# A change to a kernel

A Trainium2 kernel in raw Bass. Each change is traced through the code before it is run; then its result is given, and at the end why.

## The inputs

The reference program's inputs, by name, type and shape:

~~~text
L0_attn_hidden_states: float32 [4, 512, 512]
L0_attn_Wq: float32 [512, 2048]
L0_attn_Wk: float32 [512, 2048]
L0_attn_Wv: float32 [512, 2048]
L0_attn_Wo: float32 [2048, 512]
L0_attn_bo: float32 [512]
L0_ffn_gate_w: float32 [8, 512]
L0_ffn_gate_proj_w: float32 [8, 256, 512]
L0_ffn_up_proj_w: float32 [8, 256, 512]
L0_ffn_down_proj_w: float32 [8, 512, 256]
L0_c: float32 [4, 512]
L0_wmod: float32 [512, 3072]
L1_attn_W_in: float32 [1024, 512]
L1_attn_W_out: float32 [512, 1024]
L1_attn_A_theta: float32 [2, 512, 16]
L1_attn_B_real: float32 [2, 512, 16]
L1_attn_B_imag: float32 [2, 512, 16]
L1_attn_C_real: float32 [2, 512, 16]
L1_attn_C_imag: float32 [2, 512, 16]
L1_attn_norm_w: float32 [512]
L1_ffn_w_gate: float32 [512, 2048]
L1_ffn_w_up: float32 [512, 2048]
L1_ffn_w_down: float32 [2048, 512]
L1_c: float32 [4, 512]
L1_wmod: float32 [512, 3072]
~~~

## The kernel

This version passes the check below. Parts that the changes do not touch are left out, as marked.

~~~python
import math
from contextlib import ExitStack
import concourse.bass as bass
from concourse import mybir
F32 = mybir.dt.float32
F32R = mybir.dt.float32r
BF16 = mybir.dt.bfloat16
I32 = mybir.dt.int32
U32 = mybir.dt.uint32
ALU = mybir.AluOpType
ACT = mybir.ActivationFunctionType
AX_X = mybir.AxisListType.X
P = 128
NB = 4
S = 512
H = 512
NT = S // P
NC = H // P
GA = 8
GE = 8
# ... lines 21 to 27 left out
HI, LO = 0, 1
# ... lines 29 to 42 left out
ROW_LOADS = {"A": -32 * (GA - 1), "D": 32}
CAP = NB * S
MT = P
# ... lines 46 to 52 stand in the diff
NS = 8
SPARE = NY * P
ZW = ZERO_ROWS // P * HP // 8
# ... lines 56 to 94 left out
BACK = [("ln", 2, 0, h) for h in range(2)]
def plan_ring():
    at, n = {("ln", 0, 0, 0): 0, ("ln", 0, 0, 1): 2}, 4
# ... lines 98 to 123 left out
RING = plan_ring()
# ... lines 125 to 159 left out
def build(nc, x_in, wa, wbe, wdn, winout, coef, cT, wmod0, wmod1, gwT, bo, norm_w, out, rows_d_):
# ... lines 161 to 164 left out
    with ExitStack() as ctx:
        def sb(name, shape, dt=F32):
            return ctx.enter_context(nc.sbuf_tensor(name, shape, dt))
        def sem(name):
            return ctx.enter_context(nc.semaphore(name))
# ... lines 170 to 175 left out
        ident = sb("ident", [P, P])
        modc = sb("modc", [P, 4, 2, NC, NB])
        scT = sb("scT", [P, 2, NC, NB])
        cTs = sb("cTs", [P, 2, NC, NB])
        kcoef = sb("kcoef", [P, 8])
        gcol = sb("gcol", [P, NC, NB])
        st6 = sb("st6", [P, NT, 6])
        mv = sb("mv", [P, NT, 2])
        ve = sb("ve", [P, NT])
        tiny = sb("tiny", [P, 1])
        na = sb("na", [P, NT])
        rstd = sb("rstd", [P, NT])
        nmean = sb("nmean", [P, NT])
        pos = sb("pos", [P, 2, NB * NT], I32)
        idc = sb("idc", [P, NB * NT + NY, 2], I32)
        upper = sb("upper", [P, P])
        ones = sb("ones", [P, P])
# ... lines 193 to 198 stand in the diff
            for maker in makers:
                with ExitStack() as part:
                    outs.append(maker(lambda name, shape, dt=F32: part.enter_context(
                        nc.sbuf_tensor(name, shape, dt))))
            return outs
# ... lines 204 to 210 stand in the diff
            return a("before_WB", [P, 10240]), a("WB", [P, 3, 2, 3072], F32R)
        def second(maker):
# ... lines 213 to 225 left out
        (hT, hF, (hg, hts, sgs, pps, at, tab, sm), (_, mst), (_, WB), (W1a, W2, _, W1b), (_, xw), (_, mw, prow), (_, x0),
# ... lines 227 to 255 left out
        M = M_[:, :].rearrange("p (s c n) -> p s c n", s=2, c=NC)
# ... lines 257 to 264 left out
        def scratch(at_, *shape):
            size = math.prod(shape)
            v = stage[:, 1, at_:at_ + size]
            if len(shape) == 2:
                v = v.rearrange("p (a b) -> p a b", a=shape[0])
            elif len(shape) == 3:
                v = v.rearrange("p (a b c) -> p a b c", a=shape[0], b=shape[1])
            return v
        pmask, base, desc = scratch(0, NT + 1, 8), scratch(40, 8), scratch(48, 8)
        vv, mm, rden = scratch(56, 2, NT), scratch(64, NT), scratch(68, NT)
        rk, prod, posf = scratch(80, NT, 8), scratch(112, 2, NT, 8), scratch(176, 2, NT)
        cnt, tl, endv = scratch(184, 8), scratch(192, 8), scratch(200, 8)
        th, si, alt = scratch(208, 16), scratch(224, TABW), scratch(264, 8)
        ev, sv, pv = scratch(272, TABW), scratch(312, TABW), scratch(352, TABW)
# ... lines 279 to 284 stand in the diff
                return hb[b][:, :, 3:3 + H]
            if k >= 2 and (b % 2 == 0 or (k, b) == (3, 3)):
# ... lines 287 to 295 left out
        bank = [ctx.enter_context(nc.psum_tensor(f"bank{i}", [P, 512], F32)) for i in range(8)]
        TAIL = bank[2:4]
        NN = [(5, 4), (7, 6)]
        RT = [TAIL[RING[("rt", 0)] % 2][:, 0:NT * 8]] + [bank[0][:, b * 64:b * 64 + NT * 8] for b in range(1, NB)]
        PF = [TAIL[RING[("pf", 0)] % 2][:, 0:(NT + 1) * 8]] + [bank[1][:, b * 64:b * 64 + (NT + 1) * 8] for b in range(1, NB)]
        KV = bank[4:6]
        YB = [6, 0, 5, 1, 7]
        MB = bank[4:8]
# ... lines 304 to 333 left out
        ring_read = sem("ring_read")
# ... lines 335 to 367 left out
        pf_full = sem("b_prefixes_full")
        pf_in = sem("b_masks_counted")
# ... lines 370 to 375 stand in the diff
        th_hi = sem("b_rows_hi")
        th_lo = sem("b_rows_lo")
# ... lines 378 to 393 left out
        m_scaled = sem("m_scaled")
        m_full = sem("m_full")
        m_hi = sem("m_hi")
        m_lo = sem("m_lo")
# ... lines 398 to 418 left out
        def _(sp):
# ... lines 420 to 452 left out
            def zero_rows(g, b):
                sp.wait_ge(zero_ready, 1)
                dst = hs_d[bass.ds(((g - 1) * NB + b) * ZERO_ROWS, ZERO_ROWS), :]
                sp.dma_start(dst.rearrange("(p r) n -> p (r n)", p=P).rearrange("p (k m) -> p k m", k=8),
                             bor[:, 0:ZW].unsqueeze(1).to_broadcast([P, 8, ZW])).then_inc(zero_done, 16)
# ... lines 458 to 469 left out
            def begin_sum(b):
                if b == 0:
                    sp.dma_start(u_d[0:SPARE, :].rearrange("(k p) n -> p k n", p=P),
                                 bor[:, :].unsqueeze(1).to_broadcast([P, NY, H])).then_inc(ud_stored, 16)
# ... lines 474 to 476 left out
            def load_expert(e):
# ... lines 478 to 480 left out
                elif e == 1:
                    sp.wait_ge(ring_full, RING[("tail", *LAST_A)] + NT)
                    sp.wait_ge(sc_done[1], 16 * 2 * NT)
                    sp.wait_ge(w_all, 16)
                elif e == 2:
                    sp.wait_ge(w_all, 16 * e)
                    sp.wait_ge(m_full, NC)
# ... lines 488 to 560 left out
            def slots():
                sp.wait_ge(tab_ready, 1)
# ... lines 563 to 613 left out
        def _(pe):
# ... lines 615 to 622 left out
            def ring_slot(n, par):
                if not (isinstance(n, int) and n < 2):
                    pe.wait_ge(ring_read, n - 1)
                return TAIL[par]
            def par_of(stage, g, b, t):
                base = RING[("tail", stage, g if isinstance(g, int) else 1, b)]
# ... lines 629 to 641 left out
            def ln_part(ln, i):
# ... lines 643 to 649 left out
                if t == 0:
                    pe.wait_ge(ring_read, n if k == 2 or b == 0 else n - 1)
# ... lines 652 to 654 left out
            def need_h(k, b):
                pe.wait_ge(ring_read if k == 1 else ring_done, ln_end(k, b))
# ... lines 657 to 705 left out
            def mod_products(g, b, place):
                for i, use in mod_uses(g, b, place):
# ... lines 708 to 710 left out
                    else:
                        pe.wait_ge(ring_read, RING[("mod", i, "row")] + 1)
# ... lines 713 to 718 left out
            def pro():
# ... lines 720 to 722 left out
                for part in (SA, CA):
                    pe.wait_ge(wm_loaded[part], 16)
                    mod_product(bank[part], wm[:, part, :], 0).then_inc(mrow_full, 1)
                for part in (SA, CA):
                    pe.wait_ge(mrow_copied, part + 1)
                    mod_columns(bank[6 + part], prow[:, part, :]).then_inc(col_full, 1)
# ... lines 729 to 751 left out
            def step_a(g, b):
# ... lines 753 to 815 left out
                for pair in range(2):
                    if pair == 1 and not (first and b == 0):
                        pe.wait_ge(n_out, s * 2)
                    for i, (wl, wr) in enumerate(((HI, HI), (HI, LO), (LO, HI))):
                        for head in range(2):
                            q = slice(head * HD, (head + 1) * HD)
                            last = pe.matmul(bank[NN[pair][head]][:, :], kvb[q, wl, pair, :], qt[q, wr, pair, :],
                                             start=i == 0, stop=i == 2)
                    last.then_inc(nn_full, 1)
            def matrix_part(i, m, start=False, stop=False):
                last = pe.matmul(MB[m][:, :], mst[:, i, m * P:(m + 1) * P], mst[:, i, 512:1024], start=start, stop=stop)
                if stop:
                    last.then_inc(m_full, 1)
            def matrix_even(first, last):
                for k in range(first, last):
                    if k == 0:
# ... lines 832 to 842 stand in the diff
                    if i == 2 * NC:
                        matrix_even(0, 5)
# ... lines 845 to 852 left out
                ln_transposes((1, 3), 1)
                prefix(2)
# ... lines 855 to 870 stand in the diff
                held[i] = pe.value_load(tab[0:1, TAB_BUF, i:i + 1], min_val=0, max_val=2)
                pe.wait_ge(th_lo, i + 1)
# ... lines 873 to 878 left out
                for c in range(NC):
                    last = mm3(bank[i % 2][:, :], lambda s, c=c: hts[:, i % 2, s, c, :], lambda s, c=c: w(s, c),
# ... lines 881 to 885 left out
                last.then_inc(gu_full, 1)
            def act_transpose(i):
# ... lines 888 to 897 stand in the diff
                if i >= 2:
                    pe.wait_ge(y_evac, i - 1)
                else:
                    pe.wait_ge(m_lo, 3 + i)
                def w(s, k):
                    return WB[:, bass.ds(held[i], 1), s, 2048 + k * H:2048 + (k + 1) * H].rearrange("p a n -> p (a n)")
                for k in range(2):
                    last = mm3(bank[6 + i % 2][:, :], lambda s, k=k: at[:, i % 2, s, k, :], lambda s, k=k: w(s, k),
                               k == 0, k == 1)
                last.then_inc(dn_full, 1)
            def slots():
                pe.wait_ge(tab_ready, 1)
# ... lines 910 to 915 stand in the diff
                        down(i - 1)
                act_transpose(SLOTS - 1)
# ... lines 918 to 921 left out
            def step_c(b):
                if b == 0:
                    pe.wait_ge(m_lo, 4)
                    pe.wait_ge(y_evac, SLOTS)
                pe.wait_ge(dg_lo, NC * (b + 1))
                for t in range(NT):
                    n = NT * b + t
                    y, o = bank[YB[n % 5]], TAIL[t % 2]
                    if n >= 5:
                        pe.wait_ge(y_read, n - 4)
                    if n < 2:
                        pe.wait_ge(ring_read, ln_at(2, 0, 2 + n) + 1)
# ... lines 934 to 993 left out
        def _(act):
            def load_row(stage_, g, b):
# ... lines 996 to 998 left out
                if stage_ == "A":
                    if b >= 2:
                        act.wait_ge(ring_read, RING[("tail", "A", GA - 1, b - 2)] + NT)
                elif isinstance(g, int) and g == 0 and b < 2:
                    act.wait_ge(ring_read, RING[("tail", "A", GA - 1, b + 2)] + NT)
                elif b >= 2:
                    act.wait_ge(ring_read, ring_at(stage_, g, b - 2) + NT)
                elif isinstance(g, int):
                    act.wait_ge(ring_read, RING[("tail", stage_, g - 1, b + 2)] + NT)
                else:
                    act.wait_ge(ring_read, g * (NB * NT) + (RING[("tail", stage_, 1, b + 2)] - 2 * NB * NT + NT))
                act.dma_start(row[:, b % 2, :], rows_d[kind, b, :].partition_broadcast(P)) \
                    .then_inc(row_full[b % 2], 16)
            def wsplit(count, j, dst):
                act.wait_ge(stage_full[j % 2], count)
                act.activation(dst, stage[:, j % 2, :], ACT.Copy).then_inc(split_hi, 1)
# ... lines 1015 to 1027 left out
            def ln_out(ln, half):
# ... lines 1029 to 1036 left out
                if n0 > 0:
                    act.wait_ge(ring_read, n0)
                for i in range(2):
                    ln_out_chunk(ln, 2 * half + i)
            def ln_out_chunk(ln, c):
# ... lines 1042 to 1044 left out
                if k == 1:
                    act.activation(hF[:, c, b * S:(b + 1) * S], TAIL[n % 2][:, :], ACT.Identity,
                                   scale=modc[:, 1, 1, c, b:b + 1], bias=modc[:, 1, 0, c, b:b + 1]) \
                        .then_inc(ring_read, 1)
# ... lines 1049 to 1051 left out
                act.activation(tmp[:, n % 2, :], ln_bank(n)[:, :], ACT.Identity,
                               scale=modc[:, k, 1, c, b:b + 1], bias=modc[:, k, 0, c, b:b + 1]) \
                    .then_inc(ring_read, 1)
                act.wait_ge(ring_read, n + 1)
# ... lines 1056 to 1068 left out
            def rows_out(b, half):
                n0 = RING[("hb", b, half)]
                act.wait_ge(ring_read, n0)
                for i in range(2):
                    act.wait_ge(ring_full, n0 + i + 1)
                    act.activation(xn_of(1, b)[:, 2 * half + i, :], TAIL[(n0 + i) % 2][:, :], ACT.Copy) \
                        .then_inc(ring_read, 1)
# ... lines 1076 to 1093 left out
                load_x(3)
            def matrix_scale(part):
                act.wait_ge(m_loaded[part], 16 * 4)
# ... lines 1097 to 1106 stand in the diff
            def num_out(s, pair):
                act.wait_ge(nn_full, s * 2 + (pair + 1))
                top, low = (bank[i] for i in NN[pair])
                act.activation(rr[0:HD, pair, :], top[HD:P, :], ACT.Identity, bias=tiny[0:HD, :])
                act.activation(rr[HD:P, pair, :], low[0:HD, :], ACT.Identity, bias=tiny[HD:P, :])
                act.activation(num[0:HD, pair, :], top[0:HD, :], ACT.Copy)
                act.activation(num[HD:P, pair, :], low[HD:P, :], ACT.Copy).then_inc(n_out, 1)
            def step_a(g, b):
# ... lines 1115 to 1154 left out
                for pair in range(2):
# ... lines 1156 to 1158 left out
                    act.activation(qt[:, HI, pair, :], bank[pair][:, :], ACT.Relu).then_inc(pj_hi, 1)
                    if pair == 0 and b == 3 and last:
                        rows_out(0, 1)
                    if pair == 0:
# ... lines 1163 to 1165 left out
                        for i in range(2):
                            act.activation(kvs[:, i, :], KV[i][:, VW:2 * VW], ACT.Copy).then_inc(kv_part, 1)
# ... lines 1168 to 1208 left out
                rows_out(3, 1)
            def slots():
                def rows_hi(i):
# ... lines 1212 to 1218 stand in the diff
                    if i >= 2:
                        act.wait_ge(s_p, i - 1)
                    act.activation(sgs[:, i % 2, :].rearrange("p (k n) -> p k n", k=2),
                                   bank[i % 2][:, :].rearrange("p (k u n) -> p k u n", k=2, u=2)[:, :, 0, :], ACT.Silu) \
                        .then_inc(s_silu, 1)
                def act_hi(i):
# ... lines 1225 to 1231 stand in the diff
                        act.wait_ge(th_full, i - 2)
# ... lines 1233 to 1245 stand in the diff
                        act_hi(i - 1)
                    if i + 1 < SLOTS:
# ... lines 1248 to 1252 left out
            def back():
# ... lines 1254 to 1257 left out
                for b in range(NB):
                    for c in range(NC):
                        act.activation(dg[:, b, HI, c, :], ident[:, :], ACT.Copy, scale=gcol[:, c, b:b + 1]) \
# ... lines 1261 to 1295 left out
            def step_d(g, b):
# ... lines 1297 to 1307 left out
                for r in range(4):
# ... lines 1309 to 1319 left out
                    act.activation(hh[:, r, :], bank[r % 2][:, :], ACT.Silu).then_inc(d_silu, 1)
# ... lines 1321 to 1345 left out
                for r in range(4):
                    act.wait_ge(d_sp, s * NSP + (NSP - 3 + r))
                    act.activation(act_rows(g, b, r, HI), hh[:, r, :], ACT.Copy).then_inc(d_hi, 1)
            walk(act, pro, step_a, front, slots, back, step_c, step_d, lambda: None)
        @block.vector
        def _(dve):
# ... lines 1352 to 1355 left out
            def seq(ins, which):
                chain[which] += 1
                link(ins, {"ln": ln_chain, "p": pchain, "rt": rt_chain}[which], chain[which])
            def take(n, par, after_act=False):
                if after_act:
                    dve.wait_ge(ring_read, n)
# ... lines 1362 to 1405 left out
                seq(dve.tensor_scalar(base, iota8[:, :], float(CAP), None, ALU.mult), "rt")
                seq(dve.tensor_scalar(desc, iota8[:, :], -1.0, 8.0, ALU.mult, ALU.add), "rt")
# ... lines 1408 to 1411 left out
                    seq(dve.tensor_scalar(si[0:1, size:size + more], si[0:1, 0:more], float(size), None, ALU.add), "rt")
                    size += more
                seq(dve.tensor_scalar(th[0:1, :], si[0:1, 0:16], float(MT), None, ALU.mult), "rt")
# ... lines 1415 to 1419 left out
            def logits(b):
                copy = RT[b].rearrange("p (t e) -> p t e", t=NT)
                if b == 0:
                    n = RING[("rt", 0)]
                    dve.wait_ge(ring_read, n)
                    dve.wait_ge(ring_full, n + 1)
                    dve.tensor_copy(lg[:, :, :], copy).then_inc(ring_read, 1)
                    dve.wait_ge(ring_read, n + 1)
                else:
                    dve.wait_ge(rt_full, b)
                    seq(dve.tensor_copy(lg[:, :, :], copy), "rt")
                seq(dve.tensor_reduce(m4[:, 0, :], lg[:, :, :], AX_X, ALU.max), "rt")
                dve.tensor_tensor(lg[:, :, :], lg[:, :, :], m4[:, 0, :].unsqueeze(2).to_broadcast([P, NT, 8]),
                                  ALU.subtract).then_inc(rt_sub, 1)
            def choice(b):
                def wide(v):
                    return v.unsqueeze(2).to_broadcast([P, NT, 8])
                tt = dve.tensor_tensor
# ... lines 1438 to 1443 left out
                seq(dve.tensor_reduce(m4[:, 0, :], pe8[:, :, :], AX_X, ALU.add), "rt")
# ... lines 1445 to 1447 left out
                    seq(dve.tensor_reduce(vv[:, k, :], pe8[:, :, :], AX_X, ALU.max), "rt")
                    seq(tt(c8[:, :, :], pe8[:, :, :], wide(vv[:, k, :]), ALU.is_ge), "rt")
                    seq(tt(c8[:, :, :], c8[:, :, :], low, ALU.mult), "rt")
                    seq(dve.tensor_reduce(mm, c8[:, :, :], AX_X, ALU.max), "rt")
# ... lines 1452 to 1455 left out
                tt(pmask[:, 0:NT, :], sel[:, 0, :, :], sel[:, 1, :, :], ALU.add).then_inc(pf_in, 1)
                seq(tt(rden, vv[:, 0, :], vv[:, 1, :], ALU.add), "rt")
                seq(dve.reciprocal(rden, rden), "rt")
                seq(tt(hb[b][:, :, 0:HP:HP - 1].rearrange("p t k -> p k t"), vv, rden.unsqueeze(1).to_broadcast([P, 2, NT]), ALU.mult), "rt")
            def positions(b):
                n = RING[("pf", 0)]
                if b == 0:
                    dve.wait_ge(ring_read, n)
                dve.wait_ge(*((ring_full, n + 1) if b == 0 else (pf_full, b)))
                seq(dve.tensor_tensor(rk, PF[b][:, 0:NT * 8].rearrange("p (t e) -> p t e", t=NT),
                                      base.unsqueeze(1).to_broadcast([P, NT, 8]), ALU.add), "rt")
                total = dve.tensor_tensor(base, base, PF[b][:, NT * 8:(NT + 1) * 8], ALU.add)
                if b == 0:
                    total.then_inc(ring_read, 1)
                    dve.wait_ge(ring_read, n + 1)
                else:
                    seq(total, "rt")
                for k in range(2):
                    seq(dve.tensor_tensor(prod[:, k, :, :], sel[:, k, :, :], rk, ALU.mult), "rt")
                seq(dve.tensor_reduce(posf, prod, AX_X, ALU.add), "rt")
# ... lines 1476 to 1484 stand in the diff
                seq(tt(one(cmp), one(cnt).unsqueeze(2).to_broadcast([1, GE, 16]),
                       one(th).unsqueeze(1).to_broadcast([1, GE, 16]), ALU.is_gt), "rt")
                seq(dve.tensor_reduce(one(tl), one(cmp), AX_X, ALU.add), "rt")
                seq(tt(one(tri), one(tri), one(tl).unsqueeze(1).to_broadcast([1, GE, GE]), ALU.mult), "rt")
                seq(dve.tensor_reduce(one(endv), one(tri), AX_X, ALU.add), "rt")
                wide = [1, TABW, GE - 1]
# ... lines 1491 to 1505 stand in the diff
            def pro():
                for e in range(8):
                    dve.memset(iota8[:, e:e + 1], float(e))
                dve.memset(tiny[:, :], 1e-30)
                dve.memset(vt[:, :, HI, :, P:VW].bitcast(F32), 1.0)
                dve.memset(vt[:, :, LO, :, P:VW].bitcast(F32), 0.0).then_inc(aconst, 1)
# ... lines 1512 to 1514 left out
                for part in (SA, CA):
                    dve.wait_ge(mrow_full, part + 1)
                    dve.tensor_copy(prow[:, part, :], bank[part][0:NB, :]).then_inc(mrow_copied, 1)
                for part in (SA, CA):
                    dve.wait_ge(col_full, part + 1)
                    dve.tensor_scalar(modc[:, 0, part, :, :],
                                      bank[6 + part][:, 0:16].rearrange("p (c b) -> p c b", c=NC),
                                      float(part), None, ALU.add).then_inc(col_done, 1)
                first_split(0)
                first_split(1)
                for c in range(NC):
                    dve.wait_ge(h_hi, c + 1)
                    dve.tensor_tensor(hT[:, LO, c, 0:S], tmp[:, c % 2, :], hT[:, HI, c, 0:S].bitcast(F32),
                                      ALU.subtract).then_inc(ring_done, 1)
# ... lines 1529 to 1543 left out
            def mod_evac(g, b, place):
                for i, use in mod_uses(g, b, place):
                    n = RING[("mod", i, use)]
                    if use == "col":
                        take(n, n % 2, True)
                        dve.tensor_copy(tmp[:, n % 2, 0:16], TAIL[n % 2][:, 0:16]).then_inc(ring_read, 1)
# ... lines 1550 to 1553 left out
                    dve.wait_ge(ring_read, n)
                    dve.wait_ge(ring_full, n + 1)
                    dve.tensor_copy(mod_row[i], TAIL[n % 2][0:NB, :]).then_inc(ring_read, 1)
# ... lines 1557 to 1563 left out
            def tail_evac(stage_, g, b, t):
# ... lines 1565 to 1573 left out
                if ts == "A" and not (isinstance(tg, int) and tg == GA - 1):
                    if t == 0:
                        dve.wait_ge(ring_read, n0)
                    dve.wait_ge(ring_full, n0 + (t + 1))
                    if isinstance(tg, int) and tg == 0 and tb < NB - 1:
                        if t == 0 and tb == 0:
                            dve.wait_ge(bo_loaded, 16)
                        dve.tensor_tensor(xt, TAIL[par][:, :], bor[:, :], ALU.add).then_inc(ring_read, 1)
# ... lines 1582 to 1584 left out
                    dve.tensor_tensor(xt, TAIL[par][:, :], xt, ALU.add).then_inc(ring_read, 1)
# ... lines 1586 to 1589 left out
                if ts == "A":
                    link(dve.tensor_tensor(tmp[:, par, :], TAIL[par][:, :], xt, ALU.add), sum_done, tb * NT + t + 1)
                    dve.tensor_tensor(tmp[:, par, :], tmp[:, par, :], row[:, tb % 2, :], ALU.mult) \
                        .then_inc(ring_read, 1)
                else:
                    dve.tensor_tensor(tmp[:, par, :], TAIL[par][:, :], row[:, tb % 2, :], ALU.mult) \
                        .then_inc(ring_read, 1)
# ... lines 1597 to 1609 left out
            def out_lo(s, pair):
                dve.wait_ge(o_hi, s * 2 + (pair - 1))
                dve.tensor_tensor(ot[:, LO, pair, :], num[:, pair, :], ot[:, HI, pair, :].bitcast(F32),
                                  ALU.subtract).then_inc(o_lo, 1)
            def step_a(g, b):
# ... lines 1615 to 1618 left out
                for t in range(NT):
# ... lines 1620 to 1622 left out
                    dve.tensor_tensor(vt[:, t % 2, LO, :, 0:P],
                                      bank[t % 2][:, 256:512].rearrange("p (a n) -> p a n", a=2),
                                      vt[:, t % 2, HI, :, 0:P].bitcast(F32), ALU.subtract).then_inc(pj_lo, 1)
# ... lines 1626 to 1650 left out
                for pair in range(2):
                    dve.wait_ge(pj_hi, s * 6 + (5 + pair))
                    dve.scalar_tensor_tensor(out=qt[:, LO, pair, :], in0=bank[pair][:, :], scalar=0.0,
                                             in1=qt[:, HI, pair, :].bitcast(F32), op0=ALU.max,
                                             op1=ALU.subtract).then_inc(pj_lo, 1)
# ... lines 1656 to 1677 left out
            def front():
# ... lines 1679 to 1690 left out
                logits(2)
                stats((1, 3), range(NT))
                choice(2)
# ... lines 1694 to 1706 stand in the diff
                    if i >= 2:
                        dve.wait_ge(ta_full, i - 1)
                    dve.tensor_tensor(pps[:, i % 2, :].rearrange("p (k n) -> p k n", k=2),
                                      sgs[:, i % 2, :].rearrange("p (k n) -> p k n", k=2),
                                      bank[i % 2][:, :].rearrange("p (k u n) -> p k u n", k=2, u=2)[:, :, 1, :],
# ... lines 1712 to 1718 stand in the diff
                    if i >= NS:
                        dve.wait_ge(us_done[i % NY], added(i - NS))
                    dve.tensor_tensor(sm[:, i % NS, 0:1], hg[:, i % 3, 0:1], hg[:, i % 3, HP - 1:HP], ALU.add)
                    dve.tensor_tensor(sm[:, i % NS, 1:3].bitcast(I32), hg[:, i % 3, 1:3].bitcast(I32),
                                      idc[:, NB * NT + i % NY, :], ALU.max).then_inc(sm_done, 1)
                def weighted(i):
# ... lines 1725 to 1727 left out
                        dve.wait_ge(us_done[i % NY], added(i - NY))
                    dve.scalar_tensor_tensor(out=yt[:, i % NY, :], in0=bank[6 + i % 2][:, :], scalar=sm[:, i % NS, 0:1],
# ... lines 1730 to 1735 stand in the diff
                    if i + 1 < SLOTS:
                        rows_lo(i + 1)
                        tokens(i + 1)
# ... lines 1739 to 1743 left out
            def diagonals():
                for b in range(NB):
                    for c in range(NC):
                        dve.wait_ge(dg_hi, b * NC + c + 1)
                        dve.scalar_tensor_tensor(out=dg[:, b, LO, c, :], in0=ident[:, :], scalar=gcol[:, c, b:b + 1],
                                                 in1=dg[:, b, HI, c, :].bitcast(F32), op0=ALU.mult,
                                                 op1=ALU.subtract).then_inc(dg_lo, 1)
# ... lines 1751 to 1763 left out
            def c_scales(*whats):
# ... lines 1765 to 1775 left out
                seq(dve.tensor_scalar(r.bitcast(I32), v.bitcast(I32), -0.5, MAGIC, ALU.mult, ALU.add), "ln")
                for _ in range(3):
                    seq(dve.tensor_tensor(a_, v, r, ALU.mult), "ln")
                    seq(dve.scalar_tensor_tensor(out=a_, in0=a_, scalar=-0.5, in1=r, op0=ALU.mult, op1=ALU.mult), "ln")
                    seq(dve.scalar_tensor_tensor(out=r, in0=a_, scalar=1.5, in1=r, op0=ALU.add, op1=ALU.mult), "ln")
# ... lines 1781 to 1791 stand in the diff
                c_scales((2, 0))
                c_stats(2, 1)
# ... lines 1794 to 1798 left out
            def normed(b, tiles):
                dve.wait_ge(crow_full, 16 * (b + 1))
                col = column(("y", b))
                for t in tiles:
                    n = NT * b + t
                    dve.scalar_tensor_tensor(out=yn[:, t, :], in0=bank[YB[n % 5]][:, :],
# ... lines 1805 to 1830 left out
            def step_d(g, b):
# ... lines 1832 to 1845 left out
                tt = dve.tensor_tensor
# ... lines 1847 to 1853 left out
                for r in range(4):
                    dve.wait_ge(du_full, s * 4 + (r + 1))
                    dve.wait_ge(d_silu, s * 4 + (r + 1))
                    dve.tensor_tensor(hh[:, r, :], hh[:, r, :], bank[4 + r % 2][:, :], ALU.mult).then_inc(d_h, 1)
# ... lines 1858 to 1889 left out
                def last_lo(r):
                    dve.wait_ge(d_hi, s * 4 + (r + 1))
                    dve.tensor_tensor(act_rows(g, b, r, LO), hh[:, r, :], act_rows(g, b, r, HI).bitcast(F32),
                                      ALU.subtract).then_inc(d_lo, 1)
# ... lines 1894 to 1904 left out
            def epi():
                for t in range(NT):
# ... lines 1907 to 1909 left out
                    dve.wait_ge(ring_read, n0 + t + 1)
# ... lines 1911 to 1914 left out
        def _(pool):
# ... lines 1916 to 1922 left out
            def split_a(g, j):
                w, at = ((W1a, 0), (W1a, 1024), (W1b, 0), (W1b, 2048))[j]
# ... lines 1925 to 1928 left out
            def split_d(g, j):
                n = split_d_at(g, j)
                if j < 4:
                    w, at = (W1a, W1a, W1b, W1b)[j], (j % 2) * 2048
                    wsplit(n, j, w[:, at + 1024:at + 2048], w[:, at:at + 1024])
                else:
                    at = (j - 4) * 1024
                    wsplit(n, j, W2[:, 2048 + at:2048 + at + 1024], W2[:, at:at + 1024])
            def passed(n, count=1):
                pool.wait_ge(ring_done, n)
                pool.wait_ge(ring_read, n + count)
# ... lines 1940 to 1942 left out
            def ln_out(ln, half):
# ... lines 1944 to 1946 left out
                for i in range(2):
# ... lines 1948 to 1954 left out
                    lo_part(hT[:, LO, c, hs], tmp[:, n % 2, :], hT[:, HI, c, hs]).then_inc(ring_done, 1)
            def add_tail(tail, n0):
                ts, tg, tb = tail
                key = RING[("tail", ts, tg if isinstance(tg, int) else 1, tb)]
                for t in range(NT):
                    if ts == "A" and not (isinstance(tg, int) and tg == GA - 1):
                        pool.wait_ge(ring_done, n0 + t)
                        pool.wait_ge(ring_read, n0 + (t + 1))
                        pool.tensor_tensor(mark[:, 2:3], mark[:, 0:1], mark[:, 1:2], ALU.add).then_inc(ring_done, 1)
                        continue
                    pool.wait_ge(ring_read, n0 + t + 1)
# ... lines 1966 to 1976 left out
            def pro():
                pool.memset(ident[:, :], 0.0).then_inc(zeroed, 1)
# ... lines 1979 to 1983 left out
                pool.iota(idc[:, 0:last, 0], pattern=[[P, last]], base=SPARE, channel_multiplier=1).then_inc(id_ready, 1)
                pool.iota(idc[:, 0:last, 1], pattern=[[1, NB], [0, NT]], base=R_GB0 * NB, channel_multiplier=0) \
                    .then_inc(id_ready, 1)
                pool.iota(idc[:, last:last + NY, 0], pattern=[[P, NY]], base=0, channel_multiplier=1).then_inc(id_ready, 1)
                pool.iota(idc[:, last:last + NY, 1], pattern=[[0, NY]], base=0, channel_multiplier=0).then_inc(id_ready, 1)
# ... lines 1989 to 2007 left out
            def mod_out(g, b, place):
                for i, use in mod_uses(g, b, place):
                    n = RING[("mod", i, use)]
                    layer, part = MOD_PARTS[i]
                    pool.wait_ge(ring_read, n + 1)
                    if use == "col":
                        k, sc = 2 * layer + COL_KIND[layer, part] // 2, COL_KIND[layer, part] % 2
                        pool.tensor_scalar(modc[:, k, sc, :, :],
                                           tmp[:, n % 2, 0:16].rearrange("p (c b) -> p c b", c=NC),
                                           float(sc), None, ALU.add).then_inc(ring_done, 1)
# ... lines 2018 to 2034 left out
            def scatter(b):
# ... lines 2036 to 2039 left out
                for t in range(NT):
                    for k in range(2):
                        n = b * NT + t
                        pool.indirect_dma_start(out=places[:, :],
                                                out_offset=bass.IndirectOffsetOnAxis(ap=pos[:, k, n:n + 1], axis=0),
                                                in_=hb[b][:, t, k:k + HP - 1], in_offset=None).then_inc(sc_done[b], 16)
# ... lines 2046 to 2079 left out
            def front():
# ... lines 2081 to 2086 left out
                passed_rows(2)
                ln_out((1, 3), 0)
                ln_out((1, 3), 1)
                scatter(2)
                passed_rows(3)
                scatter(3)
            def slots():
                gates = rows_d.rearrange("k b n -> (k b) n")
                def gather_gates(i):
                    pool.wait_ge(sm_done, i + 1)
                    if i >= NY:
                        pool.wait_ge(y_evac, i - NY + 1)
                    pool.indirect_dma_start(out=gbt[:, i % NY, :], out_offset=None, in_=gates[:, :],
                                            in_offset=bass.IndirectOffsetOnAxis(
                                                ap=sm[:, i % NS, 2:3].bitcast(I32), axis=0)).then_inc(gb_full[i % NY], 16)
                def add_out(i):
                    if i > NY:
                        first = pool.value_load(tab[0:1, TAB_FIRST, i:i + 1], min_val=0, max_val=16)
# ... lines 2105 to 2110 left out
                    pool.indirect_dma_start(out=u_d[:, :],
                                            out_offset=bass.IndirectOffsetOnAxis(
                                                ap=sm[:, i % NS, 1:2].bitcast(I32), axis=0),
# ... lines 2114 to 2134 left out
            def ln_chunk(ln, c):
# ... lines 2136 to 2139 left out
                lo_part(hT[:, LO, c, hs], tmp[:, n % 2, :], hT[:, HI, c, hs]).then_inc(ring_done, 1)
# ... lines 2141 to 2147 left out
            def step_d(g, b):
# ... lines 2149 to 2168 left out
                for r in range(4):
# ... lines 2170 to 2172 left out
                    lo_part(act_rows(g, b, r, LO), hh[:, r, :], act_rows(g, b, r, HI)).then_inc(d_lo, 1)
# ... lines 2174 to 2218 left out
~~~

## The check

Each version is built for the chip and then run in the instruction-level simulator with its race detector on. The run must end, and the outputs must be finite and agree with the reference within bounds. A version can fail by a data race, a semaphore race, a deadlock, NaN or inf, wrong values, a read of memory that it has not written, or a refusal by the build. The simulator fills memory that was never written with NaN and refuses most reads of bytes that still belong to an earlier tile.

## Change 1, to the kernel above

~~~diff
--- before.py
+++ after.py
@@ -46,7 +46,8 @@
 SLOTS = (2 * NB * S + GE * (MT - 1)) // MT
 HS_ROWS = GE * CAP + NB * S
 ZERO_ROWS = HS_ROWS // (4 * (GA - 2))
-TAB_ROW, TAB_W, TAB_BUF, TAB_END, TAB_FIRST = range(5)
+TAB_ROW, TAB_W, TAB_BUF, TAB_END, TAB_FIRST, TAB_LAST = range(6)
+EARLY = 3
 TABW = 40
 HP = H + 4
 NY = 4
@@ -193,6 +194,7 @@
         iota8 = sb("iota8", [P, 8])
         gwr = sb("gwr", [P, NC, 8])
         m4 = sb("m4", [P, 2, NT])
+        passed_on = sb("passed_on", [1, EARLY])
         mark = sb("mark", [1, len(MOD_PARTS)])
         def shared(makers):
             outs = []
@@ -204,7 +206,7 @@
         def over_hT(a):
             return (a("hg", [P, 3, HP]), a("hts", [P, 2, 2, NC, MT], F32R), a("sgs", [P, 2, 256]),
                     a("pps", [P, 2, 256]), a("at", [P, 2, 2, 2, MT], F32R),
-                    a("tab", [1, 5, TABW], I32), a("sm", [P, NS, 4]))
+                    a("tab", [1, 6, TABW], I32), a("sm", [P, NS, 4]))
         def over_lo(a):
             return a("before_mst", [P, 8192]), a("mst", [P, 8, 1024])
         def over_both(a):
@@ -279,6 +281,8 @@
         tri = scratch(392, 8, 8)
         gate_, gp = scratch(456, TABW, 7), scratch(736, TABW, 7)
         cmp = scratch(736, 8, 16)
+        whole, step_ = scratch(72, 8), scratch(1016, 8)
+        srow, left, gl = scratch(80, TABW), scratch(120, EARLY), scratch(124, EARLY, 7)
         lg, pe8, c8, sel = scratch(456, NT, 8), scratch(488, NT, 8), scratch(520, NT, 8), scratch(552, 2, NT, 8)
         def xn_of(k, b):
             if k == 1:
@@ -370,6 +374,8 @@
         pos_done = sem("b_positions_done")
         sc_done = [sem(f"b_rows_scattered{b}") for b in range(NB)]
         tab_ready = sem("b_slot_table_ready")
+        tab_rows = sem("b_slot_rows_known")
+        rows_there = sem("b_first_slot_rows_scattered")
         w_all = sem("b_expert_loaded")
         hg_full = [sem(f"b_slot_rows_loaded{i}") for i in range(3)]
         th_full = sem("b_rows_transposed")
@@ -832,11 +838,11 @@
                         pe.wait_ge(n_out, 2 * NB * GA)
                         pe.wait_ge(m_scaled, 4)
                     matrix_part(2 * (k // NC), k % NC, start=k < NC)
-            def matrix_odd():
-                pe.wait_ge(m_scaled, 8)
-                for m in range(NC):
-                    for i in range(1, 8, 2):
-                        matrix_part(i, m, stop=i == 7)
+            def matrix_odd(first, last):
+                if first == 0:
+                    pe.wait_ge(m_scaled, 8)
+                for k in range(first, last):
+                    matrix_part(2 * (k % NC) + 1, k // NC, stop=k % NC == NC - 1)
             def front():
                 router(1)
                 for i in range(NT * NC):
@@ -855,16 +861,16 @@
                 router(3)
                 rows_back(3)
                 prefix(3)
-                matrix_odd()
+                matrix_odd(0, 14)
             held = {}
             def rows_transpose(i):
                 pe.wait_ge(hg_full[i % 3], 16 * (i // 3 + 1))
                 if i > 0:
                     pe.wait_ge(th_lo, i)
                 else:
-                    pe.wait_ge(m_lo, 1)
+                    pe.wait_ge(ring_read, RING[BACK[0]])
                 for c in range(NC):
-                    last = pe.transpose(bank[4][:, c * MT:(c + 1) * MT], hg[:, i % 3, 3 + c * P:3 + (c + 1) * P], ident[:, :])
+                    last = pe.transpose(bank[2][:, c * MT:(c + 1) * MT], hg[:, i % 3, 3 + c * P:3 + (c + 1) * P], ident[:, :])
                 last.then_inc(th_full, 1)
             def gate_up(i):
                 need = pe.value_load(tab[0:1, TAB_W, i:i + 1], min_val=16, max_val=16 * GE)
@@ -888,10 +894,8 @@
                 pe.wait_ge(s_p, i + 1)
                 if i > 0:
                     pe.wait_ge(at_lo, i)
-                else:
-                    pe.wait_ge(m_lo, 2)
                 for k in range(2):
-                    last = pe.transpose(bank[5][:, k * MT:(k + 1) * MT], pps[:, i % 2, k * P:(k + 1) * P], ident[:, :])
+                    last = pe.transpose(bank[3][:, k * MT:(k + 1) * MT], pps[:, i % 2, k * P:(k + 1) * P], ident[:, :])
                 last.then_inc(ta_full, 1)
             def down(i):
                 pe.wait_ge(at_lo, i + 1)
@@ -910,6 +914,7 @@
                 pe.wait_ge(n_out, 2 * NB * GA)
                 pe.wait_ge(pj_lo, 6 * NB * GA)
                 rows_transpose(0)
+                matrix_odd(14, 16)
                 for i in range(SLOTS):
                     gate_up(i)
                     if i >= 1:
@@ -1097,10 +1102,9 @@
                 for i in range(part, 8, 2):
                     act.activation(mst[:, i, 512:1024], mst[:, i, 512:1024], ACT.Copy, scale=kcoef[:, i:i + 1]) \
                         .then_inc(m_scaled, 1)
-            def matrix_hi():
-                for m in range(NC):
-                    act.wait_ge(m_full, m + 1)
-                    act.activation(M[:, HI, m, :], MB[m][:, :], ACT.Copy).then_inc(m_hi, 1)
+            def matrix_hi(m):
+                act.wait_ge(m_full, m + 1)
+                act.activation(M[:, HI, m, :], MB[m][:, :], ACT.Copy).then_inc(m_hi, 1)
             def out_hi(s, pair):
                 act.wait_ge(o_num, s * 2 + (pair - 1))
                 act.activation(ot[:, HI, pair, :], num[:, pair, :], ACT.Copy).then_inc(o_hi, 1)
@@ -1212,7 +1216,7 @@
                     act.wait_ge(th_full, i + 1)
                     if i >= 2:
                         act.wait_ge(gu_full, i - 1)
-                    act.activation(hts[:, i % 2, HI, :, :], bank[4][:, :].rearrange("p (c n) -> p c n", c=NC), ACT.Copy) \
+                    act.activation(hts[:, i % 2, HI, :, :], bank[2][:, :].rearrange("p (c n) -> p c n", c=NC), ACT.Copy) \
                         .then_inc(th_hi, 1)
                 def silu(i):
                     act.wait_ge(gu_full, i + 1)
@@ -1225,7 +1229,7 @@
                     act.wait_ge(ta_full, i + 1)
                     if i >= 2:
                         act.wait_ge(dn_full, i - 1)
-                    act.activation(at[:, i % 2, HI, :, :], bank[5][:, 0:2 * MT].rearrange("p (k n) -> p k n", k=2), ACT.Copy) \
+                    act.activation(at[:, i % 2, HI, :, :], bank[3][:, 0:2 * MT].rearrange("p (k n) -> p k n", k=2), ACT.Copy) \
                         .then_inc(at_hi, 1)
                 def rows_load(i):
                     if i >= 3:
@@ -1233,13 +1237,19 @@
                         act.wait_ge(sm_done, i - 2)
                     at_ = act.value_load(tab[0:1, TAB_ROW, i:i + 1], min_val=0, max_val=HS_ROWS - MT)
                     act.dma_start(hg[:, i % 3, :], hs_d[bass.ds(at_, MT), :]).then_inc(hg_full[i % 3], 16)
-                act.wait_ge(tab_ready, 1)
-                for b in range(NB):
+                act.wait_ge(tab_rows, 1)
+                for b in range(NB - 1):
                     act.wait_ge(sc_done[b], 16 * 2 * NT)
-                for i in range(3):
+                for i in range(EARLY):
+                    last_rows = act.value_load(tab[0:1, TAB_LAST, i:i + 1], min_val=16, max_val=16 * 2 * NT)
+                    act.wait_ge(sc_done[NB - 1], last_rows)
+                    act.activation(passed_on[0:1, i:i + 1], tiny[0:1, 0:1], ACT.Copy).then_inc(rows_there, 1)
+                    act.wait_ge(rows_there, i + 1)
                     rows_load(i)
-                matrix_hi()
                 rows_hi(0)
+                for m in range(NC):
+                    matrix_hi(m)
+                act.wait_ge(sc_done[NB - 1], 16 * 2 * NT)
                 rows_load(3)
                 for i in range(SLOTS):
                     if i >= 1:
@@ -1476,9 +1486,16 @@
                 dve.tensor_scalar(pos[:, 0, b * NT:(b + 1) * NT], posf[:, 0, :], float(HP), None, ALU.mult)
                 dve.tensor_scalar(pos[:, 1, b * NT:(b + 1) * NT], posf[:, 1, :], float(HP), 1.0, ALU.mult, ALU.add) \
                     .then_inc(pos_done, 1)
+            def one(v):
+                return v[0:1]
+            def whole_tiles():
+                seq(dve.scalar_tensor_tensor(out=one(cnt), in0=iota8[0:1, :], scalar=-float(CAP), in1=one(base),
+                                             op0=ALU.mult, op1=ALU.add), "rt")
+                seq(dve.tensor_tensor(one(cmp), one(cnt).unsqueeze(2).to_broadcast([1, GE, 16]),
+                                      one(th).unsqueeze(1).to_broadcast([1, GE, 16]), ALU.is_ge), "rt")
+                seq(dve.tensor_reduce(one(whole), one(cmp), AX_X, ALU.add), "rt")
+                seq(dve.tensor_tensor(step_[0:1, 0:GE - 1], whole[0:1, 1:GE], whole[0:1, 0:GE - 1], ALU.subtract), "rt")
             def slot_table():
-                def one(v):
-                    return v[0:1]
                 tt = dve.tensor_tensor
                 seq(dve.scalar_tensor_tensor(out=one(cnt), in0=iota8[0:1, :], scalar=-float(CAP), in1=one(base),
                                              op0=ALU.mult, op1=ALU.add), "rt")
@@ -1491,15 +1508,23 @@
                 seq(tt(one(gate_), one(si).unsqueeze(2).to_broadcast(wide),
                        endv[0:1, 0:GE - 1].unsqueeze(1).to_broadcast(wide), ALU.is_ge), "rt")
                 seq(dve.tensor_reduce(one(ev), one(gate_), AX_X, ALU.add), "rt")
-                for weight, total in ((tl, sv), (alt, pv)):
-                    seq(tt(one(gp), one(gate_), weight[0:1, 0:GE - 1].unsqueeze(1).to_broadcast(wide), ALU.mult), "rt")
-                    seq(dve.tensor_reduce(one(total), one(gp), AX_X, ALU.add), "rt")
+                seq(tt(one(gp), one(gate_), tl[0:1, 0:GE - 1].unsqueeze(1).to_broadcast(wide), ALU.mult), "rt")
+                seq(dve.tensor_reduce(one(sv), one(gp), AX_X, ALU.add), "rt")
                 seq(tt(one(sv), one(si), one(sv), ALU.subtract), "rt")
+                seq(dve.scalar_tensor_tensor(out=one(srow), in0=one(ev), scalar=float(CAP // MT), in1=one(sv),
+                                             op0=ALU.mult, op1=ALU.add), "rt")
+                seq(dve.tensor_scalar(tab[:, TAB_ROW, :], one(srow), float(MT), None, ALU.mult), "rt")
+                seq(tt(one(gl), gate_[0:1, 0:EARLY, :],
+                       step_[0:1, 0:GE - 1].unsqueeze(1).to_broadcast([1, EARLY, GE - 1]), ALU.mult), "rt")
+                seq(dve.tensor_reduce(one(left), one(gl), AX_X, ALU.add), "rt")
+                seq(dve.scalar_tensor_tensor(out=one(left), in0=one(left), scalar=whole[0:1, 0:1],
+                                             in1=sv[0:1, 0:EARLY], op0=ALU.add, op1=ALU.subtract), "rt")
+                seq(dve.tensor_scalar(one(left), one(left), 2.0, 16.0 * (2 * NT - 1), ALU.is_lt, ALU.mult), "rt")
+                dve.tensor_scalar(tab[:, TAB_LAST, 0:EARLY], one(left), 16.0, None, ALU.add).then_inc(tab_rows, 1)
+                seq(tt(one(gp), one(gate_), alt[0:1, 0:GE - 1].unsqueeze(1).to_broadcast(wide), ALU.mult), "rt")
+                seq(dve.tensor_reduce(one(pv), one(gp), AX_X, ALU.add), "rt")
                 seq(dve.tensor_scalar(tab[:, TAB_FIRST, :], one(sv), 0.0, 16.0, ALU.is_equal, ALU.mult), "rt")
-                seq(dve.scalar_tensor_tensor(out=one(sv), in0=one(ev), scalar=float(CAP // MT), in1=one(sv),
-                                             op0=ALU.mult, op1=ALU.add), "rt")
                 seq(dve.tensor_scalar(one(ev), one(ev), 1.0, 16.0, ALU.add, ALU.mult), "rt")
-                seq(dve.tensor_scalar(tab[:, TAB_ROW, :], one(sv), float(MT), None, ALU.mult), "rt")
                 seq(dve.tensor_copy(tab[:, TAB_W, :], one(ev)), "rt")
                 seq(dve.tensor_scalar(tab[:, TAB_BUF, :], one(pv), float(buffer_of(0)), None, ALU.add), "rt")
                 dve.tensor_copy(tab[:, TAB_END, 0:GE], one(endv)).then_inc(tab_ready, 1)
@@ -1694,13 +1719,13 @@
                 positions(2)
                 logits(3)
                 choice(3)
+                whole_tiles()
                 positions(3)
                 slot_table()
-                matrix_lo()
             def slots():
                 def rows_lo(i):
                     dve.wait_ge(th_hi, i + 1)
-                    dve.tensor_tensor(hts[:, i % 2, LO, :, :], bank[4][:, :].rearrange("p (c n) -> p c n", c=NC),
+                    dve.tensor_tensor(hts[:, i % 2, LO, :, :], bank[2][:, :].rearrange("p (c n) -> p c n", c=NC),
                                       hts[:, i % 2, HI, :, :].bitcast(F32), ALU.subtract).then_inc(th_lo, 1)
                 def product(i):
                     dve.wait_ge(s_silu, i + 1)
@@ -1712,7 +1737,7 @@
                                       ALU.mult).then_inc(s_p, 1)
                 def act_lo(i):
                     dve.wait_ge(at_hi, i + 1)
-                    dve.tensor_tensor(at[:, i % 2, LO, :, :], bank[5][:, 0:2 * MT].rearrange("p (k n) -> p k n", k=2),
+                    dve.tensor_tensor(at[:, i % 2, LO, :, :], bank[3][:, 0:2 * MT].rearrange("p (k n) -> p k n", k=2),
                                       at[:, i % 2, HI, :, :].bitcast(F32), ALU.subtract).then_inc(at_lo, 1)
                 def tokens(i):
                     dve.wait_ge(hg_full[i % 3], 16 * (i // 3 + 1))
@@ -1730,6 +1755,9 @@
                                              in1=gbt[:, i % NY, :], op0=ALU.mult, op1=ALU.mult).then_inc(y_evac, 1)
                 rows_lo(0)
                 tokens(0)
+                dve.wait_ge(sc_done[NB - 1], 16 * 2 * NT)
+                for m in range(NC):
+                    matrix_lo(m)
                 for i in range(SLOTS):
                     if i >= 1:
                         act_lo(i - 1)
@@ -1781,11 +1809,9 @@
                 if lns:
                     dve.scalar_tensor_tensor(out=cnm[:, lo:mid], in0=cmv[:, lo:mid, 0], scalar=-1.0, in1=crs[:, lo:mid],
                                              op0=ALU.mult, op1=ALU.mult).then_inc(c_scaled, len(lns))
-            def matrix_lo():
-                for m in range(NC):
-                    dve.wait_ge(m_hi, m + 1)
-                    dve.tensor_tensor(M[:, LO, m, :], MB[m][:, :], M[:, HI, m, :].bitcast(F32),
-                                      ALU.subtract).then_inc(m_lo, 1)
+            def matrix_lo(m):
+                dve.wait_ge(m_hi, m + 1)
+                dve.tensor_tensor(M[:, LO, m, :], MB[m][:, :], M[:, HI, m, :].bitcast(F32), ALU.subtract).then_inc(m_lo, 1)
             def back():
                 diagonals()
                 c_stats(2, 0)
~~~

### Trace

1. Hunks in order.
- Constants: `TAB_LAST` is the sixth table row, `EARLY = 3`.
- `passed_on` [1,3] is new, and `tab` grows to [1,6,40].
- New scratch: `whole` 72..80, `step_` 1016..1024, `srow` 80..120, `left` 120..123, `gl` 124..145.
- New semaphores `tab_rows` and `rows_there`.
- PE: `matrix_odd` takes a range, (0,14) in front and (14,16) after `rows_transpose(0)`. Row transposes move from bank 4 to bank 2, activation transposes from bank 5 to bank 3, and the `m_lo` waits 1 and 2 go.
- ACT: reads of banks 2 and 3, `matrix_hi(m)`, a start on `tab_rows`, and register waits on `sc_done[3]`.
- DVE: `whole_tiles`, a reordered `slot_table`, reads of banks 2 and 3, and `matrix_lo(m)` moved into `slots` behind a wait for `sc_done[3]` at 128.

2. Does the range form of `matrix_odd` keep the sums? With NC = 4, k = 0 gives i = 1, m = 0. k = 3 gives i = 7, m = 0 with stop. k = 13 gives i = 3, m = 3; k = 14 and 15 give i = 5 and 7, m = 3. The order matches the old nested loops. `m_full` reaches 3 in front and 4 after k = 15. Between k = 13 and 14 PE writes bank 2 only, so bank 7 keeps its open group.

3. Is there a cycle? ACT issues `rows_load(0..2)`, then `rows_hi(0)` waits for `th_full` 1. PE passes `tab_ready`, which DVE posts in front without any M work, then `hg_full[0]` 16, transposes, and runs k = 14, 15. ACT `matrix_hi(0..3)` gets `m_full` 1..4. DVE has done `rows_lo(0)` from `th_hi` 1, waits for the scatters, then runs `matrix_lo(0..3)` from `m_hi` 1..4. `down(0)` wants `m_lo` 3 for bank 6 and `down(1)` wants 4 for bank 7. The printed waits form no cycle; expert 2's load needs `m_full` 4, which depends on no expert load.

4. Are banks 2 and 3 free? They are `TAIL`. `rows_transpose(0)` waits `ring_read >= RING[BACK[0]]`, the count of ring entries before the back part, so the front's ring reads are done. Slot i > 0 waits `th_lo` i, after the DVE read of bank 2, which itself follows ACT's through `th_hi`. `act_transpose(0)` comes later on PE, so the same ring wait covers bank 3, and i > 0 waits `at_lo` i. `down(SLOTS-1)` waits for the last `at_lo`, so the back's PE writes follow the last bank 3 read. Banks 4 and 5 now hold only M until `matrix_lo`; `step_c` begins with `m_lo` 4.

5. Is the scratch legal? `rden` ends at 72 and `rk` starts at 80, so `whole` survives `positions(3)`. `gp` covers 736 + 280 = 1016, so `step_` starts exactly past it. `cmp` ends at 864, and `sel` (552..616), live into `positions(3)`, is not touched. `srow`, `left` and `gl` cover `rk` and `prod` only after `positions(3)` has used them. `cnt` at 184 starts where `posf` ends. Each producer and consumer pair in the new chain goes through `seq`.

6. Are the table values right? `th` holds -1, 128, ..., 1920. `is_ge` counts floor(c/128) + 1 with c the total of batches 0..2, since `whole_tiles` runs before `positions(3)`. For c = 384, `whole` = 4; tile 2 gives `left` = 2, not below 2, hence last = 16; tile 3 would give 1, hence 112 + 16 = 128. For c = 383, tile 2 gives 1 and 128. The gates sum `step_` from `whole[0]` to `whole[ev]`. So only tiles filled by batches 0..2 take the short wait. `TAB_FIRST` now reads an unmodified `sv`, and `srow` takes over the row number. Values 16 and 128 are within the `value_load` bounds.

7. Does the early read touch rows still being scattered? By step 6, batch 3 writes ranks from c upward, beyond a full tile. By actual addresses there is no overlap. The waits for batches 0..2 are at full 128. Whether the detector uses actual indirect rows is not shown.

8. Does M land on live bytes? ACT writes `M[:, HI]` before its wait for `sc_done[3]` at 128, while the scatters may be reading `hb[3]`; DVE waits for 128 before the LO half. The placement of `M_` is left out, so no overlap can be shown.

9. What does the register wait of 16 mean? Scatter(3) is the loop `for t in range(NT): for k in range(2): pool.indirect_dma_start(...).then_inc(sc_done[b], 16)`: eight DMAs, no printed wait between them, one semaphore with total 128. Every earlier printed wait on `sc_done[b]` is for 128, which only all eight together can meet. The new wait is `act.wait_ge(sc_done[NB - 1], last_rows)`, with `last_rows` = 16 for a full tile. The Trainium skill's page "DMA: Bandwidth & Descriptors" says that each of 16 engines adds its own +1, that DMAs through one queue are not ordered in completion, and that DMAs in flight on one semaphore can fill each other's counts. So 16 can be met by the first scatter, by another, or by a mixture.

10. Can that be excused? The protected rows do not depend on batch 3, so the numbers stay right; 16 serves mainly to show that Pool reached scatter(3). The detector judges the semaphore, though: several unordered increments can meet this wait, with seven more outstanding. The surrounding code avoids this shape: `hg_full` three ways, `gb_full` and `us_done` NY ways, `sc_done` per batch, and the `w_all` 16 wait in `load_expert(1)`.

11. Do `rows_there` and the activation cure it? They post i + 1 and wait for it on ACT, ordering the load behind the register wait. They leave the wait on `sc_done[3]` itself unchanged. With about 3·512·2/8 = 384 rows per expert before batch 3, slots 0 and 1 will very likely carry 16, so the short wait executes.

12. Weighing: banks, arithmetic, scratch and progress all close. Possible but unproved are an overlap of M HI with a scatter source and a whole-tensor view of the scatter. The best supported fault is the wait for 16 on a semaphore that eight in-flight DMAs raise. The expectation is a semaphore race at the first early slot; if the detector treats Pool's queue as ordered, the version would likely pass.

Verdict before the run: it fails with a semaphore race (chance of passing: 42 in 100).

### Result

The version failed with a semaphore race.

~~~text
SemaphoreRace: Activation (I-11261) waits for semaphore $178 b_rows_scattered3 >= 16, which can be met by Pool (I-16990) (incremented it to 16) and also by Pool (I-17011) (incremented it to 128): on hardware the wait may pass after either.
~~~

## Trying a fix

Step 9 found it: Activation I-11261 is the register wait on `sc_done[NB - 1]` with `last_rows` 16; Pool I-16990 and I-17011 are scatter increments to 16 and 128. The repair needs a semaphore whose steps are ordered; Pool, behind `scatter(3)`, can post both.

~~~diff
--- before.py
+++ after.py
@@ -195,5 +195,5 @@
         gwr = sb("gwr", [P, NC, 8])
         m4 = sb("m4", [P, 2, NT])
-        passed_on = sb("passed_on", [1, EARLY])
+        passed_on = sb("passed_on", [1, EARLY + 2])
         mark = sb("mark", [1, len(MOD_PARTS)])
         def shared(makers):
@@ -377,4 +377,5 @@
         tab_rows = sem("b_slot_rows_known")
         rows_there = sem("b_first_slot_rows_scattered")
+        rows_open = sem("b_rows_open")
         w_all = sem("b_expert_loaded")
         hg_full = [sem(f"b_slot_rows_loaded{i}") for i in range(3)]
@@ -1242,6 +1243,6 @@
                     act.wait_ge(sc_done[b], 16 * 2 * NT)
                 for i in range(EARLY):
-                    last_rows = act.value_load(tab[0:1, TAB_LAST, i:i + 1], min_val=16, max_val=16 * 2 * NT)
-                    act.wait_ge(sc_done[NB - 1], last_rows)
+                    last_rows = act.value_load(tab[0:1, TAB_LAST, i:i + 1], min_val=1, max_val=2)
+                    act.wait_ge(rows_open, last_rows)
                     act.activation(passed_on[0:1, i:i + 1], tiny[0:1, 0:1], ACT.Copy).then_inc(rows_there, 1)
                     act.wait_ge(rows_there, i + 1)
@@ -1520,6 +1521,5 @@
                 seq(dve.scalar_tensor_tensor(out=one(left), in0=one(left), scalar=whole[0:1, 0:1],
                                              in1=sv[0:1, 0:EARLY], op0=ALU.add, op1=ALU.subtract), "rt")
-                seq(dve.tensor_scalar(one(left), one(left), 2.0, 16.0 * (2 * NT - 1), ALU.is_lt, ALU.mult), "rt")
-                dve.tensor_scalar(tab[:, TAB_LAST, 0:EARLY], one(left), 16.0, None, ALU.add).then_inc(tab_rows, 1)
+                dve.tensor_scalar(tab[:, TAB_LAST, 0:EARLY], one(left), 2.0, 1.0, ALU.is_lt, ALU.add).then_inc(tab_rows, 1)
                 seq(tt(one(gp), one(gate_), alt[0:1, 0:GE - 1].unsqueeze(1).to_broadcast(wide), ALU.mult), "rt")
                 seq(dve.tensor_reduce(one(pv), one(gp), AX_X, ALU.add), "rt")
@@ -2117,4 +2117,8 @@
                 passed_rows(3)
                 scatter(3)
+                pool.memset(passed_on[0:1, EARLY:EARLY + 1], 0.0).then_inc(rows_open, 1)
+                pool.wait_ge(rows_open, 1)
+                pool.wait_ge(sc_done[NB - 1], 16 * 2 * NT)
+                pool.memset(passed_on[0:1, EARLY + 1:EARLY + 2], 0.0).then_inc(rows_open, 1)
             def slots():
                 gates = rows_d.rearrange("k b n -> (k b) n")
~~~

A full tile waits for `rows_open` 1, any other for 2, and the second increment is ordered after the first, so neither wait is ambiguous. Pool's wait for 128 depends on no slot work, so no cycle appears. The new cost is one semaphore and two floats. Still open are the detector's view of the indirect scatter rows and `M[:, HI]`, which is written before 128 and may overlap a scatter source. Chance of passing: 66 in 100.

The patched version passed the check.

The pass confirms that two ordered Pool increments behind `rows_open` cure the fault for the check; the patched version was not run on a chip. The early loads stay. The first mark now waits until Pool has issued all eight scatters, and Pool waits for 128 before its slot work. "The new cost is one semaphore and two floats" omits two memsets and two Pool waits. No other printed place needs mending.

## Why change 1 failed

A wait for at least a count leaves open an increment that is ordered neither after the wait nor after the increments that it counted and that can meet the wait in their place; that rule follows from how the check treats semaphores. The eight scatters of a batch are not ordered among themselves. Before the change every printed wait on `sc_done[b]` was for 128, which counts all eight and leaves none over.

By the code, a chip's data would not be harmed (not run). The short wait is chosen only for tiles filled by batches 0 to 2, each awaited at 128, so it does not matter which increment meets it. Tiles that need batch 3 waited for all eight.

On a chip. Only the checker objects to this; by the code and the pages no harm to the result on a chip follows (not run).

The trace in hindsight. The forecast of the trace was right. Step 9 decided it, step 10 separated the semaphore from the data, which stay right, and step 11 rightly found that `rows_there` does not mend the wait. Recounted and holding: 112 + 16 = 128; `whole` is 4 at 384 and 3 at 383; `gp` ends at 1016; `m_full` is 3 after k = 13. Step 8 rested on the left-out placement of `M_`, and step 7 on how the detector sees indirect rows. The patched version keeps both the early loads and `M[:, HI]` before ACT's wait for 128, and it passes, so neither failed in the simulator; the chip is not settled by that.

To carry over. When a wait does not count every increment of its semaphore, check each increment left over: it is safe if it is ordered after the wait, or after the increments that the wait counted. One that is ordered after neither and can meet the wait in their place is refused by this checker, even where the data do not depend on which one landed.
